# A change to a kernel

A Trainium2 kernel in raw Bass. Each change is traced through the code before it is run; then its result is given, and at the end why.

## The inputs

The reference program's inputs, by name, type and shape:

~~~text
L0_attn_x: float32 [4, 1024, 128]
L0_attn_ln1_w: float32 [128]
L0_attn_ln2_w: float32 [128]
L0_attn_w_in: float32 [256, 128]
L0_attn_w_gate: float32 [256, 128]
L0_attn_a_param: float32 [256]
L0_attn_w_a: float32 [256, 256]
L0_attn_w_out: float32 [128, 256]
L0_attn_w_mlp_gate: float32 [512, 128]
L0_attn_w_mlp_up: float32 [512, 128]
L0_attn_w_mlp_down: float32 [128, 512]
L0_ffn_gate_w: float32 [128, 8]
L0_ffn_Wg: float32 [8, 128, 352]
L0_ffn_Wu: float32 [8, 128, 352]
L0_ffn_Wd: float32 [8, 352, 128]
L0_ffn_Sg: float32 [128, 176]
L0_ffn_Su: float32 [128, 176]
L0_ffn_Sd: float32 [176, 128]
~~~

## The kernel

This version passes the check below. Parts that the changes do not touch are left out, as marked.

~~~python
from contextlib import ExitStack
import concourse.bass as bass
from concourse import mybir
F32 = mybir.dt.float32
F32R = mybir.dt.float32r
I32 = mybir.dt.int32
ALU = mybir.AluOpType
ACT = mybir.ActivationFunctionType
AX = mybir.AxisListType
P = 128
def gated_recurrent_moe_kernel(
    nc: bass.Bass,
    x: bass.AP,
    ln1_w: bass.AP,
    ln2_w: bass.AP,
    w_in: bass.AP,
    w_gate: bass.AP,
    a_param: bass.AP,
    w_a: bass.AP,
    w_out: bass.AP,
    w_mlp_gate: bass.AP,
    w_mlp_up: bass.AP,
# ... lines 23 to 31 left out
):
    BATCH, T, H = x.shape
    REC = w_in.shape[0]
    INTER = w_mlp_gate.shape[0]
    E, _, I = Wg.shape
    IS = Sg.shape[1]
    TOK = BATCH * T
    NT = TOK // P
    BT = 4
    BLK = BT * P
    NB = TOK // BLK
    RC = REC // P
    IC = INTER // P
    EC = -(-I // P)
    SC = -(-IS // P)
    IR = IS - P
    GATES = P // 2
    TILES = 2 * TOK // P + E - 1
    SLOTS = TILES * P
    LOOPED = (TILES - 2) // 8 * 8
    QT = NT // 4
    FRONT = 6
    RING = 8
    BLANKS = 7
    W = P + 2
    ROW = P + 2
    BIG = 3.0e38
    ROOM = 2 * NT * E + TILES * E + NT * (P + 6)
    assert NB == 8 and H == P and T % BLK == 0 and T // BLK == 2 and IC == 4 and RC == 2 and SC == 2 and IR <= GATES
    xt = x.rearrange("b (t p) d -> p (b t) d", p=P)
    ot = out.rearrange("b (t p) d -> p (b t) d", p=P)
    slots = nc.dram_tensor("slots", (SLOTS, ROW), F32, kind="Internal").ap()
    moved = nc.dram_tensor("moved", (2 * TOK + BLANKS * P, P), F32, kind="Internal").ap()
    with ExitStack() as ctx:
        def sb(name, shape, dt=F32):
            return ctx.enter_context(nc.sbuf_tensor(name, shape, dt))
        def sem(name):
            return ctx.enter_context(nc.semaphore(name))
        pair = [ctx.enter_context(nc.psum_tensor(f"pair{i}", [P, 2, 512], F32)) for i in range(3)]
        turned = ctx.enter_context(nc.psum_tensor("turned", [P, 512], F32))
        bytok = ctx.enter_context(nc.psum_tensor("bytok", [P, 512], F32))
# ... lines 73 to 85 left out
        NREC = 3 * RC
# ... lines 87 to 102 left out
        r1 = sb("r1", [P, NT])
        part_hi = sb("part_hi", [P, BLK], F32R)
        part_lo = sb("part_lo", [P, BLK], F32R)
        m1 = sb("m1", [P, NT])
        m2 = sb("m2", [P, NT])
# ... lines 108 to 122 left out
        h_tok = sb("h_tok", [P, BT, P])
        hT_hi = sb("hT_hi", [P, BLK], F32R)
        hT_lo = sb("hT_lo", [P, BLK], F32R)
        rec_room = sb("rec_room", [P, 3 * RC * BLK])
        x_in, t_gate, t_decay = (
            rec_room[:, n * RC * BLK : (n + 1) * RC * BLK].rearrange("p (c t) -> p c t", c=RC) for n in range(3)
        )
        act_room = sb("act_room", [P, (2 + IC + SC) * BLK])
        silu_b, mlp_act, sh_act = (
            act_room[:, a * BLK : b * BLK].rearrange("p (c t) -> p c t", t=BLK)
            for a, b in ((0, 2), (2, 2 + IC), (2 + IC, 2 + IC + SC))
        )
        decay = sb("decay", [P, RC, BLK])
        state = sb("state", [P, RC, BLK])
        square = rest = root = t_decay
        feed = x_in
        y = t_gate
        carry = sb("carry", [P, RC])
        results = sb("results", [P, 2 * NT * P])
        s_tok = results[:, 0 : NT * P].rearrange("p (t d) -> p t d", d=P)
        shared = results[:, NT * P :].rearrange("p (t d) -> p t d", d=P)
        blank = results[:, 3 * BLK : 3 * BLK + BLANKS * ROW].rearrange("p (k d) -> p k d", d=ROW)
        raw_up = results[:, 5 * BLK : 5 * BLK + 2 * 2 * I].rearrange("p (e i) -> p e i", e=2)
        assert BLANKS * ROW <= 2 * BLK and 2 * 2 * I <= 3 * BLK
        ssq = sb("ssq", [P, BT])
        rms2 = sb("rms2", [P, BT])
        r2 = sb("r2", [P, BT])
        h2_tok = sb("h2_tok", [P, BT, P])
        squares = h2_tok
        h2_hi = sb("h2_hi", [P, BLK], F32R)
        h2_lo = sb("h2_lo", [P, BLK], F32R)
        xT = results[:, NT * P :].rearrange("p (b t) -> p b t", t=BLK)
        xe_hi = part_hi[:, 0 : 2 * P].rearrange("p (k d) -> p k d", d=P)
        xe_lo = part_lo[:, 0 : 2 * P].rearrange("p (k d) -> p k d", d=P)
        actT = rec_room[:, 0 : 2 * EC * P].rearrange("p (k d) -> p k d", k=2)
        silu_e = rec_room[:, 2 * RC * BLK : 2 * RC * BLK + 2 * I].rearrange("p (k d) -> p k d", k=2)
        y_tile = state[:, :, :].rearrange("p a b -> p (a b)")[:, 0 : 4 * P].rearrange("p (k d) -> p k d", d=P)
        act_e = sb("act_e", [P, 2, EC * P])
        def carve(base, at, shape):
            size = 1
            for n in shape[1:]:
                size *= n
            flat = base[:, at[0] : at[0] + size]
            at[0] += size
            assert at[0] <= base.shape[1]
            if len(shape) == 2:
                return flat
            if len(shape) == 3:
                return flat.rearrange("p (a b) -> p a b", b=shape[2])
            assert len(shape) == 5
            return flat.rearrange("p (a b c d) -> p a b c d", b=shape[2], c=shape[3], d=shape[4])
        rec_raw = [0]
        raw_rec = carve(rec_room, rec_raw, [P, 2 * RC, P])
        raw_a = carve(rec_room, rec_raw, [P, RC, REC])
        raw_out = carve(rec_room, rec_raw, [P, REC])
        raw_down = carve(rec_room, rec_raw, [P, INTER])
        wa_t = carve(rec_room, rec_raw, [P, RC, REC])
        act_raw = [0]
        raw_mlp = carve(act_room, act_raw, [P, 2 * IC, P])
        raw_shared = carve(act_room, act_raw, [P, 3 * P])
        room = sb("room", [P, ROOM])
        early = [0]
        rank_of = carve(room, early, [P, NT, E])
        tile_no = carve(room, early, [P, TILES, E])
        restart = carve(room, early, [P, E, NT])
        st6 = carve(room, early, [P, NT, 6])
        routing = [early[0]]
        x_sb = carve(room, early, [P, NT, P])
        logit = carve(room, routing, [P, NT, E])
        first = carve(room, routing, [P, NT, E])
        second = carve(room, routing, [P, NT, E])
        scratch = carve(room, routing, [P, NT, E])
        chosen = carve(room, routing, [P, E, NT])
        ranked = carve(room, routing, [P, 2, E * NT])
        ranks = ranked[:, 0, :].rearrange("p (e t) -> p e t", t=NT)
        count = ranked[:, 1, :].rearrange("p (e t) -> p e t", t=NT)
        steps = carve(room, routing, [P, E, NT])
        offset = carve(room, routing, [P, E, NT])
        slot = carve(room, routing, [P, E, NT])
        passed = carve(room, routing, [P, TILES, E])
        x_back = room[:, 0 : NT * P].rearrange("p (t d) -> p t d", d=P)
        last_results = wd_sb[:, :, :].rearrange("p e i -> p (e i)")[:, 0:BLK].rearrange("p (t d) -> p t d", d=P)
        x_tile = room[:, NT * P : NT * P + RING * W].rearrange("p (k d) -> p k d", d=W)
        x_loaded = [sem(f"x_loaded{b}") for b in range(NB)]
        rec_loaded = sem("rec_loaded")
        out_loaded = sem("out_loaded")
        small_loaded = sem("small_loaded")
        mlp_loaded = sem("mlp_loaded")
        shared_loaded = sem("shared_loaded")
        up_loaded = [sem(f"up_loaded{j}") for j in range(2)]
        down_loaded = sem("down_loaded")
        zeroed = sem("zeroed")
        pads_ready = sem("pads_ready")
        blank_step = sem("blank_step")
        blank_ready = sem("blank_ready")
        consts_ready = sem("consts_ready")
        const_step = sem("const_step")
        stats_done = sem("stats_done")
        std_done = sem("std_done")
        msq_done = sem("msq_done")
        rms1_done = sem("rms1_done")
        ranks_taken = sem("ranks_taken")
        xn_done = [sem(f"xn_done{b}") for b in range(NB)]
        shift_done = sem("shift_done")
        ap_half_done = sem("ap_half_done")
        r1_done = sem("r1_done")
        rstd_done = sem("rstd_done")
        wT_done = sem("wT_done")
        wT_taken = sem("wT_taken")
        waT_done = sem("waT_done")
        w_hi_done = sem("w_hi_done")
        w_lo_done = sem("w_lo_done")
        sh_hi_done = sem("sh_hi_done")
        sh_lo_done = sem("sh_lo_done")
        waT_taken = sem("waT_taken")
# ... lines 238 to 242 left out
        r2_done = sem("r2_done")
        product_done = sem("product_done")
        up_hi_done = sem("up_hi_done")
        up_lo_done = sem("up_lo_done")
# ... lines 247 to 272 left out
        t_gate_done = sem("t_gate_done")
        root_done = sem("root_done")
        y_done = sem("y_done")
        proj_done = sem("proj_done")
        mid_done = sem("mid_done")
        ssq_done = sem("ssq_done")
        rms2_done = sem("rms2_done")
        h2_done = sem("h2_done")
        h2T_done = sem("h2T_done")
        h2_hi_done = sem("h2_hi_done")
        h2_lo_done = sem("h2_lo_done")
        silu_done = sem("silu_done")
        sh_act_done = sem("sh_act_done")
        mlp_act_done = sem("mlp_act_done")
        sh_out_done = sem("sh_out_done")
        shared_done = sem("shared_done")
        mlp_out_done = sem("mlp_out_done")
        s_done = sem("s_done")
        tile_loaded = [sem(f"tile_loaded{i}") for i in range(RING)]
        eT_done = sem("eT_done")
        e_hi_done = sem("e_hi_done")
        e_lo_done = sem("e_lo_done")
        e_up_done = sem("e_up_done")
        e_silu_done = sem("e_silu_done")
        e_act_done = sem("e_act_done")
        e_actT_done = sem("e_actT_done")
        e_copy_done = sem("e_copy_done")
        e_down_done = sem("e_down_done")
        e_out_done = sem("e_out_done")
        tile_back = [sem(f"tile_back{i}") for i in range(RING)]
        added = [sem(f"added{f}") for f in range(NB)]
        x_again = sem("x_again")
        silu_f_done = sem("silu_f_done")
        final_done = sem("final_done")
        last_loaded = sem("last_loaded")
        last_step = sem("last_step")
        out_stored = sem("out_stored")
        GROUPS = [(0, 2 * RC), (2 * RC, NREC), (NREC, NREC + IC), (NREC + IC, NREC + 2 * IC)]
        PAIRS = 3 + SC + IC
        assert PAIRS % 3 == 0
        block = ctx.enter_context(nc.Block())
        @block.sync
        def _(sp):
            def load_x(b):
                sp.dma_start(x_sb[:, b * BT : (b + 1) * BT, :], xt[:, b * BT : (b + 1) * BT, :]).then_inc(x_loaded[b], 16)
            for b in range(4):
                load_x(b)
            sp.dma_start(ln1[:, :], ln1_w.rearrange("(p o) -> p o", o=1)).then_inc(small_loaded, 16)
            sp.dma_start(ln2[:, :], ln2_w.rearrange("(p o) -> p o", o=1)).then_inc(small_loaded, 16)
            for c in range(RC):
                sp.dma_start(ap_sb[:, c : c + 1], a_param[c * P : (c + 1) * P].rearrange("(p o) -> p o", o=1)).then_inc(
                    small_loaded, 16
                )
            sp.dma_start(raw_router[:, :], gate_w).then_inc(small_loaded, 16)
            for b in range(4, NB):
                load_x(b)
            sp.dma_start(raw_out[:, :], w_out).then_inc(out_loaded, 16)
            sp.dma_start(raw_down[:, :], w_mlp_down).then_inc(out_loaded, 16)
            sp.dma_start(raw_mlp[:, 0:IC, :], w_mlp_gate.rearrange("(c p) h -> p c h", p=P)).then_inc(mlp_loaded, 16)
            sp.dma_start(raw_mlp[:, IC:, :], w_mlp_up.rearrange("(c p) h -> p c h", p=P)).then_inc(mlp_loaded, 16)
            sp.wait_ge(pads_ready, 2)
            for src, at in ((Sg[:, 0:P], 0), (Su[:, 0:P], P), (Su[:, P:], 2 * P), (Sg[:, P:], 2 * P + GATES)):
                sp.dma_start(raw_shared[:, at : at + src.shape[1]], src).then_inc(shared_loaded, 16)
            sp.dma_start(sd_sb[:, 0, :], Sd[0:P, :]).then_inc(shared_loaded, 16)
            sp.dma_start(sd_sb[0:IR, 1, :], Sd[P:IS, :]).then_inc(shared_loaded, 16)
            def load_up(e):
                sp.dma_start(raw_up[:, e % 2, 0:I], Wg[e]).then_inc(up_loaded[e % 2], 16)
                sp.dma_start(raw_up[:, e % 2, I:], Wu[e]).then_inc(up_loaded[e % 2], 16)
            for e in range(2):
                load_up(e)
            for c in range(EC):
                n = min(P, I - c * P)
                sp.dma_start(
                    wd_sb[0:n, :, c * P : (c + 1) * P], Wd[:, c * P : c * P + n, :].rearrange("e i h -> i e h")
                ).then_inc(down_loaded, 16)
            sp.wait_ge(blank_ready, 1)
            for t in range(0, TILES, BLANKS):
                n = min(BLANKS, TILES - t)
                sp.dma_start(slots[t * P : (t + n) * P, :].rearrange("(k p) d -> p k d", p=P),
                             blank[:, 0:n, :]).then_inc(zeroed, 16)
            for e in range(2, E):
                sp.wait_ge(up_lo_done, e - 1)
                load_up(e)
            sp.wait_ge(experts_known, 1)
            sp.dma_start(x_back[:, :, :], xt[:, :, :]).then_inc(x_again, 16)
            def load_tile(t):
                sp.dma_start(x_tile[:, t % RING, 0:ROW], slots[t * P : (t + 1) * P, :]).then_inc(tile_loaded[t % RING], 16)
            for c in range(2):
                for h in range(2):
                    sp.wait_ge(scattered[c][h], 16 * NT // 2)
            for t in range(RING):
                load_tile(t)
            for t in range(RING, TILES):
                sp.wait_ge(tile_back[t % RING], 16 * (t // RING))
                load_tile(t)
            def store(t0, t1):
                sp.dma_start(ot[:, t0:t1, :], shared[:, t0:t1, :]).then_inc(out_stored, 16)
            for f in range(NB - 1):
                sp.wait_ge(final_done, f + 1)
                store(f * BT, (f + 1) * BT)
            for h in range(2):
                sp.wait_ge(final_done, NB + h)
                store((NB - 1) * BT + h * BT // 2, (NB - 1) * BT + (h + 1) * BT // 2)
            sp.wait_ge(out_stored, 16 * (NB + 1))
        @block.gpsimd
        def _(pool):
            pool.memset(act_e[:, :, :], 0.0).then_inc(blank_step, 1)
            pool.memset(blank[:, :, :], 0.0).then_inc(blank_step, 1)
            pool.wait_ge(blank_step, 2)
            pool.iota(blank[:, :, P].bitcast(I32), pattern=[[P, BLANKS]], base=2 * TOK,
                      channel_multiplier=1).then_inc(blank_ready, 1)
            pool.iota(home, pattern=[[P, NT]], base=0, channel_multiplier=1).then_inc(home_moved, 1)
            pool.memset(ident[:, :], 0.0).then_inc(const_step, 1)
            pool.memset(ones[:, :], 1.0).then_inc(const_step, 1)
            pool.memset(below[:, :], 1.0).then_inc(const_step, 1)
            pool.memset(rank_of[:, :, :], 0.0).then_inc(const_step, 1)
            pool.memset(raw_shared[:, 2 * P :], 0.0).then_inc(pads_ready, 1)
            pool.memset(wd_sb[:, :, (EC - 1) * P :], 0.0).then_inc(pads_ready, 1)
            pool.wait_ge(const_step, 4)
            pool.affine_select(
                out=ident[:, :], in_=ident[:, :], compare_op=ALU.not_equal, fill=1.0, base=0,
                pattern=[[-1, P]], channel_multiplier=1,
            ).then_inc(consts_ready, 1)
            pool.affine_select(
                out=below[:, :], in_=below[:, :], compare_op=ALU.is_gt, fill=0.0, base=0,
                pattern=[[1, P]], channel_multiplier=-1,
            ).then_inc(consts_ready, 1)
            pool.iota(rank_of[:, :, :], pattern=[[0, NT], [-1, E]], base=E, channel_multiplier=0,
                      allow_small_or_imprecise_dtypes=True).then_inc(consts_ready, 1)
            pool.iota(tile_no[:, :, :], pattern=[[1, TILES], [0, E]], base=0, channel_multiplier=0,
                      allow_small_or_imprecise_dtypes=True).then_inc(consts_ready, 1)
            pool.memset(restart[:, :, :], 1.0).then_inc(const_step, 1)
            pool.memset(keep[:, :], 0.0).then_inc(const_step, 1)
            pool.wait_ge(const_step, 6)
            pool.memset(restart[:, :, 0:1], 0.0).then_inc(consts_ready, 1)
            pool.memset(keep[:, 1 : NB : 2], 1.0).then_inc(consts_ready, 1)
            def scatter(c, t):
                pool.indirect_dma_start(
                    slots, bass.IndirectOffsetOnAxis(ap=slot_i[:, c, t : t + 1], axis=0), xn[:, t, 0:ROW], None
                ).then_inc(scattered[c][t // (NT // 2)], 16)
# ... lines 413 to 420 left out
            for h in range(2):
                some = slice(h * NT // 2, (h + 1) * NT // 2)
                pool.wait_ge(scattered[0][h], 16 * NT // 2)
                pool.tensor_scalar(home[:, some], home[:, some], TOK, None, ALU.add).then_inc(home_moved, 1)
                pool.tensor_copy(weight[:, some], p2[:, some]).then_inc(home_moved, 1)
                pool.wait_ge(home_moved, 3 + 2 * h)
                for t in range(h * NT // 2, (h + 1) * NT // 2):
                    scatter(1, t)
            for t in range(TILES):
                pool.wait_ge(e_out_done, t + 4)
                pool.indirect_dma_start(
                    moved, bass.IndirectOffsetOnAxis(ap=x_tile[:, t % RING, P : P + 1].bitcast(I32), axis=0),
                    y_tile[:, t % 4, :], None
                ).then_inc(tile_back[t % RING], 16)
            def add_results(f, c):
                if c == 0:
                    pool.wait_ge(shared_done, f + 1)
                else:
                    pool.wait_ge(added[f], 16)
                pool.dma_start(
                    shared[:, f * BT : (f + 1) * BT, :],
                    moved[c * TOK + f * BLK : c * TOK + (f + 1) * BLK, :].rearrange("(t p) d -> p t d", p=P),
                    accum_op=ALU.add,
                ).then_inc(added[f], 16)
            for k in range(RING):
                pool.wait_ge(tile_back[k], 16 * -(-(TILES - k) // RING))
            for f in range(FRONT):
                add_results(f, 0)
            for f in range(FRONT):
                add_results(f, 1)
            pool.dma_start(
                last_results[:, :, :], moved[(NB - 1) * BLK : NB * BLK, :].rearrange("(t p) d -> p t d", p=P)
            ).then_inc(last_loaded, 16)
            for c in range(2):
                add_results(NB - 2, c)
            pool.wait_ge(last_loaded, 16)
            pool.dma_start(
                last_results[:, :, :], moved[TOK + (NB - 1) * BLK : TOK + NB * BLK, :].rearrange("(t p) d -> p t d", p=P),
                accum_op=ALU.add,
            ).then_inc(last_loaded, 16)
        @block.tensor
        def _(pe):
            def split_product(dst, c_hi, c_lo, m_hi, m_lo):
                pe.matmul(dst, c_hi, m_hi, start=True, stop=False)
                pe.matmul(dst, c_lo, m_hi, start=False, stop=False)
                return pe.matmul(dst, c_hi, m_lo, start=False, stop=True)
            banks = [pair[0][:, 0, :], pair[0][:, 1, :], pair[1][:, 0, :], pair[1][:, 1, :]]
            def turn_weights(bank, tiles):
                for c, tile in enumerate(tiles):
                    last = pe.transpose(bank[:, c * P : (c + 1) * P], tile, ident[:, :])
                return last
            def columns(ap, count):
                return [ap[:, c * P : (c + 1) * P] for c in range(count)]
            pe.wait_ge(consts_ready, 1)
            pe.wait_ge(rec_loaded, 16 * 3)
            turn_weights(turned, [raw_a[:, c, j * P : (j + 1) * P] for j in range(RC) for c in range(RC)]).then_inc(
                waT_done, 1
            )
            turn_weights(banks[0], [raw_rec[:, c, :] for c in range(2 * RC)]).then_inc(wT_done, 1)
            pe.wait_ge(waT_taken, 1)
            for j in range(RC):
                last = pe.matmul(banks[3][:, 0:REC], raw_rec[:, j, :], wa_t[:, j, :], start=(j == 0), stop=(j == RC - 1))
            last.then_inc(wT_done, 1)
            router_banks = (bytok, pair[2][:, 0, :])
            logits_ps = pair[2][:, 1, 0 : NT * E].rearrange("p (t e) -> p t e", e=E)
            def turn_x(b):
                pe.wait_ge(xn_done[b], 1)
                if b >= 2:
                    pe.wait_ge(router_xT_taken, b - 1)
                for k in range(BT):
                    last = pe.transpose(router_banks[b % 2][:, k * P : (k + 1) * P], xn[:, b * BT + k, 0:P], ident[:, :])
                last.then_inc(router_xT_done, 1)
            def logits(b):
                pe.wait_ge(router_xT_taken, b + 1)
                for k in range(BT):
# ... lines 496 to 498 left out
            def turn_h(b):
                pe.wait_ge(h_done, b + 1)
                for k in range(BT):
                    last = pe.transpose(turned[:, k * P : (k + 1) * P], h_tok[:, k, :], ident[:, :])
                last.then_inc(hT_done, 1)
            def rec_chunk(n, c):
                w = (2 * RC, 0, RC)[n] + c
                return split_product(pair[n][:, c, :], w_hi[:, w, :], w_lo[:, w, :], hT_hi[:, :], hT_lo[:, :])
# ... lines 507 to 521 left out
            def shared_up(b, ahead):
                pe.wait_ge(xT_lo_done, b + 1)
                for c in range(SC):
                    pe.wait_ge((t_decay_done, x_in_done)[c], b + 1 + min(ahead, 1))
                    for g in range(2 - c):
                        cols = slice((2 * c + g) * P, (2 * c + g + 1) * P)
                        last = split_product(pair[c][:, g, :], sh_hi[:, cols], sh_lo[:, cols], part_hi[:, :],
                                             part_lo[:, :])
# ... lines 530 to 535 left out
            def shared_down(b):
                pe.wait_ge(sh_act_done, b * SC + SC)
                pe.wait_ge(s_done, b + 1)
                for c in range(SC):
                    rows = (P, IR)[c]
                    for k in range(BT):
                        last = pe.matmul(bytok[:, k * P : (k + 1) * P], sh_act[0:rows, c, k * P : (k + 1) * P],
                                         sd_sb[0:rows, c, :], start=(c == 0 and k == 0), stop=(c == SC - 1),
                                         skip_group_check=True)
                last.then_inc(sh_out_done, 1)
# ... lines 546 to 561 left out
            def mlp_down(b, alone=False, middle=None):
                if alone:
                    pe.wait_ge(last_step, 1)
                else:
                    pe.wait_ge(mid_done, b + 2)
# ... lines 567 to 583 left out
            def run_block(b, ahead=2, before=1, projected=0):
                if not projected:
                    project(b)
                after = b if before else None
                if not before:
                    pe.wait_ge(wT_taken, 2)
                if ahead:
                    pe.wait_ge(hT_lo_done, b + 2)
                    rec_pair(0, after)
                if not before:
                    pe.wait_ge(w_lo_done, 4)
                if ahead:
                    rec_pair(1, after)
                if not before:
                    rank_tokens()
                if ahead:
                    rec_pair(2, after)
                if not before:
                    pe.wait_ge(sh_lo_done, 1)
                    pe.wait_ge(ranks_taken, 1)
                if before and not ahead:
                    mlp_down(b - 1)
                shared_up(b, ahead)
                if before and ahead:
                    mlp_down(b - 1, middle=lambda: turn_h2(b))
                else:
                    turn_h2(b)
                mlp_up(b, ahead)
# ... lines 612 to 643 left out
            def e_turn(i, j):
                pe.wait_ge(tile_loaded[j % RING], i * 16 + (j // RING + 1) * 16)
                pe.transpose(turned[:, 0:P], x_tile[:, j % RING, 0:P], ident[:, :]).then_inc(eT_done, 1)
# ... lines 647 to 686 left out
            def e_step(i, j):
                e_up(i, j + 1)
                e_down(i, j - 1)
                e_turn_act(i, j)
# ... lines 691 to 707 left out
        def _(act):
            def root_of_variance(n):
                act.wait_ge(stats_done, n + 1)
                some = slice(n * QT, (n + 1) * QT)
                act.activation(std[:, some], mv[:, some, 1], ACT.Sqrt, bias=tiny[:, 0:1]).then_inc(std_done, 1)
            def root_of_mean_square(n):
                act.wait_ge(msq_done, n + 1)
                some = slice(n * QT, (n + 1) * QT)
                act.activation(rms1[:, some], msq[:, some], ACT.Sqrt, bias=tiny[:, 1:2]).then_inc(rms1_done, 1)
            def take(dst, src, scale=1.0):
                return act.activation(dst.rearrange("p a b -> p (a b)"), src, ACT.Copy, scale=scale)
            def take_x(b):
                act.wait_ge(router_xT_done, b + 1)
                act.activation(xT[:, b, :], (bytok[:, :], pair[2][:, 0, :])[b % 2], ACT.Copy).then_inc(router_xT_taken, 1)
            def h_hi(b):
                act.wait_ge(hT_done, b + 1)
                act.activation(hT_hi[:, :], turned[:, :], ACT.Copy).then_inc(hT_hi_done, 1)
            def weight_hi(n, src, ln):
                c0, c1 = GROUPS[n]
                act.activation(w_hi[:, c0:c1, :].rearrange("p a b -> p (a b)"), src, ACT.Copy,
                               scale=ln[:, 0:1]).then_inc(w_hi_done, 1)
            def up_weight_hi(b, j):
                act.wait_ge(up_loaded[j], b * 32)
                act.activation(up_hi[:, bass.ds(b * 2 + (j - 2), 1), :].rearrange("p a b -> p (a b)"), raw_up[:, j, :],
                               ACT.Copy).then_inc(up_hi_done, 1)
# ... lines 733 to 773 left out
            def rec_x_in(q):
                act.wait_ge(pair_done, q + 2)
                act.activation(x_in[:, :, :], pair[1][:, :, :], ACT.Copy).then_inc(x_in_done, 1)
            def rec_gate(q):
                act.wait_ge(pair_done, q + 3)
                act.activation(t_gate[:, :, :], pair[2][:, :, :], ACT.Tanh, scale=0.5).then_inc(t_gate_done, 1)
            def rec_root(b):
                act.wait_ge(rest_done, b + 1)
                act.activation(root[:, :, :], rest[:, :, :], ACT.Sqrt, bias=tiny[:, 2:3]).then_inc(root_done, 1)
            def mid_squares(b):
                act.wait_ge(mid_done, b + 1)
                for k in range(BT):
                    act.activation(squares[:, k, :], s_tok[:, b * BT + k, :], ACT.Square,
                                   accum_out=ssq[:, k : k + 1]).then_inc(ssq_done, 1)
            def mid_root(b):
                act.wait_ge(ssq_done, b * BT + BT)
                act.activation(rms2[:, :], ssq[:, :], ACT.Sqrt, bias=tiny[:, 1:2], scale=1.0 / H).then_inc(rms2_done, 1)
# ... lines 791 to 805 left out
            def silu_final(f):
                act.wait_ge(added[f], 32)
                rows = shared[:, f * BT : (f + 1) * BT, :]
                act.activation(rows, rows, ACT.Silu).then_inc(silu_f_done, 1)
            def take_shared(b):
                act.wait_ge(sh_out_done, b + 1)
                act.activation(shared[:, bass.ds(b * BT, BT), :].rearrange("p t d -> p (t d)"), bytok[:, :],
                               ACT.Copy).then_inc(shared_done, 1)
            def run_block(b, ahead=2, first=0, split=0):
                q = b * PAIRS + 3
                if not first:
                    block_x_hi(b)
                mid_squares(b)
                if ahead:
                    rec_decay(b + 1, q)
                if ahead:
                    rec_x_in(q)
                if first:
                    experts_gap()
                mid_root(b)
                if ahead:
                    rec_root(b + 1)
                for n in range(SC):
                    take_silu(b, n, q + 3 * min(ahead, 1) + n)
                    if n == 0:
                        act.wait_ge(h2T_done, b + 1)
                        act.activation(h2_hi[:, :], turned[:, :], ACT.Copy).then_inc(h2_hi_done, 1)
                        if ahead:
                            rec_gate(q)
                if not ahead:
                    for f in range(2, 4):
                        silu_final(f)
                for n in range(SC, SC + IC):
                    if split and n >= SC + 2:
                        up_weight_hi(b, n - (SC + 2))
                    if ahead == 1 and n == SC + IC - 1:
                        silu_final(0)
                    take_silu(b, n, q + 3 * min(ahead, 1) + n)
                    if n == SC + 1:
                        if ahead:
                            take_shared(b)
                        else:
                            for f in range(4, NB - 1):
                                silu_final(f)
                        if ahead > 1:
                            h_hi(b + 2)
# ... lines 852 to 871 left out
            def experts_gap():
                act.wait_ge(gap_done, 1)
                act.activation(egap[:, :], gap[:, :], ACT.Exp).then_inc(egap_done, 1)
# ... lines 875 to 879 left out
            def e_hi(i, j):
                act.wait_ge(eT_done, i * RING + (j + 1))
                act.activation(xe_hi[:, j % 2, :], turned[:, 0:P], ACT.Copy).then_inc(e_hi_done, 1)
# ... lines 883 to 887 left out
            def e_copy(i, j):
                act.wait_ge(e_actT_done, i * RING + (j + 1))
                act.activation(actT[:, j % 2, :], pair[2][:, 0, 0 : EC * P], ACT.Copy).then_inc(e_copy_done, 1)
# ... lines 891 to 897 left out
            def e_step(i, j):
                e_hi(i, j + 2)
                e_silu(i, j + 1)
                e_copy(i, j)
# ... lines 902 to 914 left out
            run_block(NB - 1, ahead=0)
            act.wait_ge(last_step, 1)
            act.activation(shared[:, NT - BT :, :], shared[:, NT - BT :, :], ACT.Silu).then_inc(silu_f_done, 1)
        @block.vector
        def _(dve):
            def flat(ap):
                return ap.rearrange("p a b -> p (a b)")
            def each(ap):
                return ap.unsqueeze(2).to_broadcast([P, NT, E])
# ... lines 924 to 935 left out
            def scales(n):
                some = slice(n * QT, (n + 1) * QT)
                dve.wait_ge(std_done, n + 1)
                dve.reciprocal(rstd[:, some], std[:, some]).then_inc(rstd_done, 1)
# ... lines 940 to 945 left out
            def h_scales(n):
                some = slice(n * QT, (n + 1) * QT)
                dve.wait_ge(rms1_done, n + 1)
                dve.reciprocal(r1[:, some], rms1[:, some]).then_inc(r1_done, 1)
# ... lines 950 to 954 left out
            def x_lo(b):
                dve.wait_ge(xT_hi_done, b + 1)
                dve.tensor_tensor(part_lo[:, :], xT[:, bass.ds(b, 1), :].rearrange("p b t -> p (b t)"),
                                  part_hi[:, :].bitcast(F32), ALU.subtract).then_inc(xT_lo_done, 1)
# ... lines 959 to 974 left out
            def make_h(b):
                for k in range(BT):
                    t = b * BT + k
                    last = dve.tensor_scalar(h_tok[:, k, :], xn[:, t, 0:P], r1[:, bass.ds(t, 1)], None, ALU.mult)
                last.then_inc(h_done, 1)
            def h_lo(b):
                dve.wait_ge(hT_hi_done, b + 1)
                dve.tensor_tensor(hT_lo[:, :], turned[:, :], hT_hi[:, :].bitcast(F32), ALU.subtract).then_inc(
                    hT_lo_done, 1
                )
            def make_decay(b):
                dve.wait_ge(t_decay_done, b + 1)
                dve.tensor_scalar(decay[:, :, :], t_decay[:, :, :], 0.5, 0.5, ALU.mult, ALU.add).then_inc(decay_done, 1)
            def make_square(b):
                dve.wait_ge(decay_done, b + 1)
                dve.tensor_tensor(square[:, :, :], decay[:, :, :], decay[:, :, :], ALU.mult).then_inc(square_done, 1)
            def make_rest(b):
                dve.wait_ge(square_done, b + 1)
                dve.tensor_scalar(rest[:, :, :], square[:, :, :], -1.0, 1.0, ALU.mult, ALU.add).then_inc(rest_done, 1)
            def make_feed(b):
                dve.wait_ge(x_in_done, b + 1)
                dve.wait_ge(root_done, b + 1)
                dve.tensor_tensor(feed[:, :, :], root[:, :, :], x_in[:, :, :], ALU.mult).then_inc(feed_done, 1)
            def scan(b):
                dve.wait_ge(feed_done, b + 1)
                dve.wait_ge(carry_done, b + 1)
                for c in range(RC):
                    dve.tensor_tensor_scan(state[:, c, :], decay[:, c, :], feed[:, c, :], carry[:, c : c + 1],
                                           ALU.mult, ALU.add).then_inc(scan_done, 1)
            def make_y(b):
                dve.wait_ge(t_gate_done, b + 1)
                dve.wait_ge(scan_done, b * RC + RC)
                dve.tensor_scalar(carry[:, :], state[:, :, BLK - 1], keep[:, bass.ds(b + 1, 1)], None,
                                  ALU.mult).then_inc(carry_done, 1)
                dve.scalar_tensor_tensor(out=flat(y[:, :, :]), in0=flat(t_gate[:, :, :]), scalar=1.0,
                                         in1=flat(state[:, :, :]), op0=ALU.add, op1=ALU.mult).then_inc(y_done, 1)
            def tokens(ap, b):
                return ap[:, bass.ds(b * BT, BT), :].rearrange("p t d -> p (t d)")
            def middle(b):
                dve.wait_ge(proj_done, b + 1)
                dve.tensor_tensor(s_tok[:, bass.ds(b * BT, BT), :], bytok[:, :].rearrange("p (t d) -> p t d", d=P),
                                  xn[:, bass.ds(b * BT, BT), 0:P], ALU.add).then_inc(mid_done, 1)
            def make_h2(b):
                dve.wait_ge(rms2_done, b + 1)
                dve.reciprocal(r2[:, :], rms2[:, :]).then_inc(r2_done, 1)
                dve.wait_ge(r2_done, b + 1)
                for k in range(BT):
                    last = dve.tensor_scalar(h2_tok[:, k, :], s_tok[:, b * BT + k, :], r2[:, k : k + 1], None, ALU.mult)
                last.then_inc(h2_done, 1)
            def make_h2_lo(b):
# ... lines 1025 to 1028 left out
            def shared_act(b, c):
                dve.wait_ge(silu_done, b * (SC + IC) + (c + 1))
                rows = (P, IR)[c]
                dve.tensor_tensor(sh_act[0:rows, c, :], silu_b[0:rows, c, :], pair[c][0:rows, 1 - c, :],
                                  ALU.mult).then_inc(sh_act_done, 1)
            def mlp_product(b, j):
                n = SC + j
                dve.wait_ge(silu_done, b * (SC + IC) + (n + 1))
                dve.tensor_tensor(mlp_act[:, j, :], silu_b[:, n % 2, :], pair[n % 3][:, 1, :], ALU.mult).then_inc(
                    mlp_act_done, 1
                )
            def make_s(b):
                dve.wait_ge(mlp_out_done, b + 1)
                dve.tensor_tensor(tokens(s_tok, b), bytok[:, :], tokens(s_tok, b), ALU.add).then_inc(s_done, 1)
            step = [0]
            def routed(ins):
                step[0] += 1
                ins.then_inc(route_step, 1)
            def follow():
                dve.wait_ge(route_step, step[0])
            def take_logits():
                dve.wait_ge(logits_done, NB)
                dve.tensor_copy(flat(logit[:, :, :]), pair[2][:, 1, 0 : NT * E]).then_inc(logits_taken, 1)
# ... lines 1052 to 1056 left out
            def mark_top(top):
                follow()
                routed(dve.tensor_tensor(scratch[:, :, :], logit[:, :, :], each(top[:, :]), ALU.is_equal))
            def rank_marks():
                follow()
                routed(dve.tensor_tensor(scratch[:, :, :], scratch[:, :, :], rank_of[:, :, :], ALU.mult))
            def best_mark():
                follow()
                routed(dve.tensor_reduce(best[:, :], scratch[:, :, :], AX.X, ALU.max))
            def pick(one_hot):
                follow()
                routed(dve.tensor_tensor(one_hot[:, :, :], scratch[:, :, :], each(best[:, :]), ALU.is_equal))
            def drop_first():
                follow()
                routed(dve.scalar_tensor_tensor(out=logit[:, :, :], in0=first[:, :, :], scalar=-BIG,
                                                in1=logit[:, :, :], op0=ALU.mult, op1=ALU.add))
            def both_choices():
                follow()
                dve.tensor_tensor(chosen[:, :, :].rearrange("p e t -> p t e"), first[:, :, :], second[:, :, :],
                                  ALU.add).then_inc(chosen_done, 1)
                dve.tensor_tensor(gap[:, :], m2[:, :], m1[:, :], ALU.subtract).then_inc(gap_done, 1)
            def take_ranks():
                dve.wait_ge(ranks_done, 1)
                dve.tensor_copy(flat(ranked[:, :, :]), turned[:, :]).then_inc(ranks_taken, 1)
            def expert_totals():
                dve.wait_ge(ranks_taken, 1)
                routed(dve.tensor_reduce(total[:, :], count[:, :, :], AX.X, ALU.add))
            def count_steps():
                routed(dve.tensor_copy(steps[:, :, 1:], count[:, :, 0 : NT - 1]))
            def round_up():
                follow()
                routed(dve.tensor_scalar(total_i[:, :], total[:, :], float(P - 1), None, ALU.add))
            def whole_tiles():
                follow()
                routed(dve.tensor_scalar(tiles_i[:, :], total_i[:, :], 7, None, ALU.logical_shift_right))
            def float_tiles():
                follow()
                routed(dve.tensor_copy(tiles[:, :], tiles_i[:, :]))
            def tile_ends():
                follow()
                routed(dve.tensor_tensor_scan(tiles_to[:, :], ones[:, 0:E], tiles[:, :], 0.0, ALU.mult, ALU.add))
            def tile_starts():
                follow()
                routed(dve.tensor_tensor(tiles_from[:, :], tiles_to[:, :], tiles[:, :], ALU.subtract))
            def first_steps():
                follow()
                routed(dve.tensor_scalar(steps[:, :, 0], tiles_from[:, :], float(P), None, ALU.mult))
            def offsets():
                follow()
                routed(dve.tensor_tensor_scan(flat(offset[:, :, :]), flat(restart[:, :, :]), flat(steps[:, :, :]), 0.0,
                                              ALU.mult, ALU.add))
            def add_ranks():
                follow()
                routed(dve.tensor_tensor(slot[:, :, :], offset[:, :, :], ranks[:, :, :], ALU.add))
            def mark_slots(one_hot):
                follow()
                routed(dve.tensor_tensor(scratch[:, :, :], one_hot[:, :, :],
                                         slot[:, :, :].rearrange("p e t -> p t e"), ALU.mult))
            def sum_slots(c):
                follow()
                routed(dve.tensor_reduce(slot_f[:, c, :], scratch[:, :, :], AX.X, ALU.add))
            def whole_slots():
                follow()
                dve.tensor_copy(slot_i[:, :, :], slot_f[:, :, :]).then_inc(slots_known, 1)
            def share_sum():
                dve.wait_ge(egap_done, 1)
                routed(dve.tensor_scalar(esum[:, :], egap[:, :], 1.0, None, ALU.add))
            def first_share():
                follow()
                routed(dve.reciprocal(weight, esum[:, :]))
            def second_share():
                follow()
                dve.tensor_tensor(p2[:, :], egap[:, :], weight, ALU.mult).then_inc(weights_ready, 1)
            def tiles_passed():
                routed(dve.tensor_tensor(passed[:, :, :], tile_no[:, :, :],
                                         tiles_to[:, :].unsqueeze(1).to_broadcast([P, TILES, E]), ALU.is_ge))
            def count_passed():
                follow()
                routed(dve.tensor_reduce(expert_f[:, :], passed[:, :, :], AX.X, ALU.add))
            def last_expert():
                follow()
                dve.tensor_scalar(expert_i[:, :], expert_f[:, :], float(E - 1), None, ALU.min).then_inc(
                    experts_known, 1
                )
            def gate(f):
                rows = slice(f * BT, (f + 1) * BT)
                dve.wait_ge(silu_f_done, f + 1)
                dve.wait_ge(s_done, f + 2)
                dve.tensor_tensor(shared[:, rows, :], shared[:, rows, :], s_tok[:, rows, :], ALU.mult).then_inc(
                    product_done, 1
                )
            def add_x(f):
                rows = slice(f * BT, (f + 1) * BT)
                dve.wait_ge(product_done, f + 1)
                dve.wait_ge(x_again, 16)
                dve.tensor_tensor(shared[:, rows, :], shared[:, rows, :], x_back[:, rows, :], ALU.add).then_inc(
                    final_done, 1
                )
            def run_block(b, ahead=2, before=1, state_free=None, split=0):
                x_lo(b)
                middle(b)
                if not ahead:
                    gate(1)
                    add_x(1)
                if ahead:
                    make_decay(b + 1)
                    make_square(b + 1)
                if ahead:
                    make_rest(b + 1)
                make_h2(b)
                if not ahead:
                    make_s(b - 1)
                if ahead:
                    make_feed(b + 1)
                shared_act(b, 0)
                make_h2_lo(b)
                if state_free:
                    state_free()
                if ahead:
                    scan(b + 1)
                shared_act(b, 1)
                if before and ahead:
                    make_s(b - 1)
                if ahead > 1:
                    make_h(b + 2)
                if not ahead:
                    gate(2)
                    add_x(2)
                mlp_product(b, 0)
                if ahead:
                    make_y(b + 1)
                if not ahead:
                    gate(3)
                mlp_product(b, 1)
                if not ahead:
                    add_x(3)
                    last_shared()
                    gate(4)
                    add_x(4)
                if ahead > 1:
                    h_lo(b + 2)
                for j in range(2, IC):
                    if split:
                        up_weight_lo(b, j - 2)
                    if not ahead and j == IC - 1:
                        gate(5)
                    mlp_product(b, j)
            dve.memset(carry[:, :], 0.0).then_inc(carry_done, 1)
            dve.engine_nop().then_inc(s_done, 1)
            dve.engine_nop().then_inc(e_out_done, 3)
            dve.engine_nop().then_inc(e_act_done, 1)
            dve.engine_nop().then_inc(e_copy_done, 2)
            statistics(0)
            statistics(1)
            scales(0)
            normalise(0)
            h_scales(0)
            dve.wait_ge(r1_done, 1)
            dve.wait_ge(xn_done[0], 1)
            make_h(0)
            scales(1)
            normalise(1)
            weight_lo(0, pair[0][:, 0, :], ln1)
            weight_lo(1, pair[1][:, 1, 0:REC], ln1)
            statistics(2)
            h_lo(0)
            scales(2)
            statistics(3)
            scales(3)
            normalise(6)
            dve.wait_ge(small_loaded, 16 * (3 + RC))
            dve.tensor_scalar(ap_half[:, :], ap_sb[:, :], 0.5, None, ALU.mult).then_inc(ap_half_done, 1)
            h_scales(1)
# ... lines 1230 to 1302 left out
            def e_lo(i, j):
                dve.wait_ge(e_hi_done, i * RING + (j + 1))
                dve.tensor_tensor(xe_lo[:, j % 2, :], turned[:, 0:P], xe_hi[:, j % 2, :].bitcast(F32),
                                  ALU.subtract).then_inc(e_lo_done, 1)
# ... lines 1307 to 1315 left out
                    dve.wait_ge(tile_back[(j - 4) % RING], i * 16 + ((j - 4) // RING + 1) * 16)
                dve.tensor_scalar(y_tile[:, j % 4, :], pair[2][:, 1, 0:P], x_tile[:, j % RING, P + 1 : P + 2], None,
                                  ALU.mult).then_inc(e_out_done, 1)
            e_lo(0, 0)
            e_lo(0, 1)
            e_act(0, 0)
            e_lo(0, 2)
            e_act(0, 1)
            def e_step(i, j):
                e_lo(i, j + 2)
                e_act(i, j + 1)
                e_out(i, j - 1)
            for j in range(1, RING):
                e_step(0, j)
            with dve.Fori(1, LOOPED // RING) as i:
                for j in range(RING):
                    e_step(i, j)
            for t in range(LOOPED, TILES):
                if t + 2 < TILES:
                    e_lo(0, t + 2)
                if t + 1 < TILES:
                    e_act(0, t + 1)
                e_out(0, t - 1)
            e_out(0, TILES - 1)
            def last_shared():
                dve.wait_ge(sh_out_done, NB)
                dve.wait_ge(last_loaded, 32)
                dve.tensor_tensor(shared[:, NT - BT :, :], bytok[:, :].rearrange("p (t d) -> p t d", d=P),
                                  last_results[:, :, :], ALU.add).then_inc(last_step, 1)
            def tiles_stored():
                for k in range(RING):
                    dve.wait_ge(tile_back[k], 16 * -(-(TILES - k) // RING))
            run_block(NB - 2, ahead=1, state_free=tiles_stored)
            gate(0)
            add_x(0)
            run_block(NB - 1, ahead=0)
            add_x(5)
            gate(NB - 2)
            add_x(NB - 2)
            last = slice(NT - BT, NT)
            dve.wait_ge(silu_f_done, NB)
            dve.tensor_tensor(s_tok[:, last, :], s_tok[:, last, :], shared[:, last, :], ALU.mult).then_inc(last_step, 1)
            dve.wait_ge(last_step, 2)
            dve.tensor_tensor(s_tok[:, last, :], s_tok[:, last, :], x_back[:, last, :], ALU.add).then_inc(last_step, 1)
            dve.wait_ge(mlp_out_done, NB)
            for h in range(2):
                part = slice(NT - BT + h * BT // 2, NT - BT + (h + 1) * BT // 2)
                mlp = bytok[:, h * BLK // 2 : (h + 1) * BLK // 2].rearrange("p (t d) -> p t d", d=P)
                dve.tensor_tensor(shared[:, part, :], mlp, shared[:, part, :], ALU.mult).then_inc(last_step, 1)
                dve.wait_ge(last_step, 4 + h)
                dve.tensor_tensor(shared[:, part, :], shared[:, part, :], s_tok[:, part, :], ALU.add).then_inc(
                    final_done, 1
                )
    return nc
_INS = [
    "L0_attn_x", "L0_attn_ln1_w", "L0_attn_ln2_w", "L0_attn_w_in", "L0_attn_w_gate", "L0_attn_a_param", "L0_attn_w_a",
    "L0_attn_w_out", "L0_attn_w_mlp_gate", "L0_attn_w_mlp_up", "L0_attn_w_mlp_down", "L0_ffn_gate_w", "L0_ffn_Wg",
    "L0_ffn_Wu", "L0_ffn_Wd", "L0_ffn_Sg", "L0_ffn_Su", "L0_ffn_Sd",
]
_OUTS = [((4, 1024, 128), "float32")]
def kernel(**inputs):
    import numpy as _np
    import concourse.bacc as _bacc
    from concourse import mybir as _mybir
    from concourse.bass_utils import run_bass_kernel_spmd as _run
    nc = _bacc.Bacc("TRN2", target_bir_lowering=False, num_devices=1)
    arrays, args = {}, []
    for name in _INS:
        a = _np.ascontiguousarray(inputs[name])
        arrays[f"in_{name}_dram"] = a
        args.append(nc.dram_tensor(f"in_{name}_dram", a.shape, _mybir.dt.from_np(a.dtype), kind="ExternalInput").ap())
    for i, (shape, dtype) in enumerate(_OUTS):
        dt = _mybir.dt.from_np(_np.dtype(dtype))
        args.append(nc.dram_tensor(f"out_{i}_dram", shape, dt, kind="ExternalOutput").ap())
    gated_recurrent_moe_kernel(nc, *args)
    r = _run(nc, [arrays], core_ids=[0])
    got = tuple(r.results[0][f"out_{i}_dram"] for i in range(len(_OUTS)))
    return got[0]
~~~

## The check

Each version is built for the chip and then run in the instruction-level simulator with its race detector on. The run must end, and the outputs must be finite and agree with the reference within bounds. A version can fail by a data race, a semaphore race, a deadlock, NaN or inf, wrong values, a read of memory that it has not written, or a refusal by the build. The simulator fills memory that was never written with NaN and refuses most reads of bytes that still belong to an earlier tile.

## Change 1, to the kernel above

~~~diff
--- before.py
+++ after.py
@@ -200,7 +200,7 @@
         offset = carve(room, routing, [P, E, NT])
         slot = carve(room, routing, [P, E, NT])
         passed = carve(room, routing, [P, TILES, E])
-        x_back = room[:, 0 : NT * P].rearrange("p (t d) -> p t d", d=P)
+        x_back = room[:, 0 : BLK].rearrange("p (t d) -> p t d", d=P)
         last_results = wd_sb[:, :, :].rearrange("p e i -> p (e i)")[:, 0:BLK].rearrange("p (t d) -> p t d", d=P)
         x_tile = room[:, NT * P : NT * P + RING * W].rearrange("p (k d) -> p k d", d=W)
         x_loaded = [sem(f"x_loaded{b}") for b in range(NB)]
@@ -304,6 +304,8 @@
         x_again = sem("x_again")
         silu_f_done = sem("silu_f_done")
         final_done = sem("final_done")
+        prefilled = sem("prefilled")
+        out_added = sem("out_added")
         last_loaded = sem("last_loaded")
         last_step = sem("last_step")
         out_stored = sem("out_stored")
@@ -354,7 +356,9 @@
                 sp.wait_ge(up_lo_done, e - 1)
                 load_up(e)
             sp.wait_ge(experts_known, 1)
-            sp.dma_start(x_back[:, :, :], xt[:, :, :]).then_inc(x_again, 16)
+            sp.dma_start(x_back[:, :, :], xt[:, NT - BT :, :]).then_inc(x_again, 16)
+            sp.dma_start(out[0 : BATCH - 1, :, :], x[0 : BATCH - 1, :, :]).then_inc(prefilled, 16)
+            sp.dma_start(out[BATCH - 1, 0 : BLK, :], x[BATCH - 1, 0 : BLK, :]).then_inc(prefilled, 16)
             def load_tile(t):
                 sp.dma_start(x_tile[:, t % RING, 0:ROW], slots[t * P : (t + 1) * P, :]).then_inc(tile_loaded[t % RING], 16)
             for c in range(2):
@@ -367,13 +371,10 @@
                 load_tile(t)
             def store(t0, t1):
                 sp.dma_start(ot[:, t0:t1, :], shared[:, t0:t1, :]).then_inc(out_stored, 16)
-            for f in range(NB - 1):
-                sp.wait_ge(final_done, f + 1)
-                store(f * BT, (f + 1) * BT)
             for h in range(2):
-                sp.wait_ge(final_done, NB + h)
+                sp.wait_ge(final_done, 1 + h)
                 store((NB - 1) * BT + h * BT // 2, (NB - 1) * BT + (h + 1) * BT // 2)
-            sp.wait_ge(out_stored, 16 * (NB + 1))
+            sp.wait_ge(out_stored, 32)
         @block.gpsimd
         def _(pool):
             pool.memset(act_e[:, :, :], 0.0).then_inc(blank_step, 1)
@@ -458,6 +459,12 @@
                 last_results[:, :, :], moved[TOK + (NB - 1) * BLK : TOK + NB * BLK, :].rearrange("(t p) d -> p t d", p=P),
                 accum_op=ALU.add,
             ).then_inc(last_loaded, 16)
+            pool.wait_ge(prefilled, 32)
+            for f in range(NB - 1):
+                pool.wait_ge(product_done, f + 1)
+                pool.dma_start(ot[:, f * BT : (f + 1) * BT, :], shared[:, f * BT : (f + 1) * BT, :],
+                               accum_op=ALU.add).then_inc(out_added, 16)
+            pool.wait_ge(out_added, 16 * (NB - 1))
         @block.tensor
         def _(pe):
             def split_product(dst, c_hi, c_lo, m_hi, m_lo):
@@ -1145,19 +1152,11 @@
                 dve.tensor_tensor(shared[:, rows, :], shared[:, rows, :], s_tok[:, rows, :], ALU.mult).then_inc(
                     product_done, 1
                 )
-            def add_x(f):
-                rows = slice(f * BT, (f + 1) * BT)
-                dve.wait_ge(product_done, f + 1)
-                dve.wait_ge(x_again, 16)
-                dve.tensor_tensor(shared[:, rows, :], shared[:, rows, :], x_back[:, rows, :], ALU.add).then_inc(
-                    final_done, 1
-                )
             def run_block(b, ahead=2, before=1, state_free=None, split=0):
                 x_lo(b)
                 middle(b)
                 if not ahead:
                     gate(1)
-                    add_x(1)
                 if ahead:
                     make_decay(b + 1)
                     make_square(b + 1)
@@ -1181,7 +1180,6 @@
                     make_h(b + 2)
                 if not ahead:
                     gate(2)
-                    add_x(2)
                 mlp_product(b, 0)
                 if ahead:
                     make_y(b + 1)
@@ -1189,10 +1187,8 @@
                     gate(3)
                 mlp_product(b, 1)
                 if not ahead:
-                    add_x(3)
                     last_shared()
                     gate(4)
-                    add_x(4)
                 if ahead > 1:
                     h_lo(b + 2)
                 for j in range(2, IC):
@@ -1347,16 +1343,14 @@
                     dve.wait_ge(tile_back[k], 16 * -(-(TILES - k) // RING))
             run_block(NB - 2, ahead=1, state_free=tiles_stored)
             gate(0)
-            add_x(0)
             run_block(NB - 1, ahead=0)
-            add_x(5)
             gate(NB - 2)
-            add_x(NB - 2)
             last = slice(NT - BT, NT)
             dve.wait_ge(silu_f_done, NB)
+            dve.wait_ge(x_again, 16)
             dve.tensor_tensor(s_tok[:, last, :], s_tok[:, last, :], shared[:, last, :], ALU.mult).then_inc(last_step, 1)
             dve.wait_ge(last_step, 2)
-            dve.tensor_tensor(s_tok[:, last, :], s_tok[:, last, :], x_back[:, last, :], ALU.add).then_inc(last_step, 1)
+            dve.tensor_tensor(s_tok[:, last, :], s_tok[:, last, :], x_back[:, :, :], ALU.add).then_inc(last_step, 1)
             dve.wait_ge(mlp_out_done, NB)
             for h in range(2):
                 part = slice(NT - BT + h * BT // 2, NT - BT + (h + 1) * BT // 2)
~~~

### Trace

1. The hunks, in order.
 - `x_back` shrinks from columns `0 : NT * P` of `room` (4096) to `0 : BLK` (512), which gives shape [128, 4, 128].
 - Semaphores `prefilled` and `out_added` are new.
 - SP loads only `xt[:, NT - BT :, :]` into `x_back`, and issues two DRAM to DRAM copies from `x` into `out`, each adding 16 to `prefilled`.
 - SP no longer stores blocks 0 to 6. Its final waits become `final_done` 1 and 2, then `out_stored` 32.
 - Pool gains a wait for `prefilled`, seven accumulating DMAs from `shared` into `ot` gated by `product_done`, and a wait on `out_added`.
 - DVE loses `add_x` and all its calls, with the `product_done` and `x_again` waits.
 - DVE gains `wait_ge(x_again, 16)` in the tail, and the last add reads all of `x_back`.

2. Shapes of `x_back`. The assert gives NB = 8 with BLK = 512, so TOK = 4096, NT = 32 and BT = 4. The source `xt[:, 28:32, :]` is [128, 4, 128], and `room[:, 0:512]` viewed as `(t d)` has the same shape. In the last add, `s_tok[:, 28:32, :]` and `x_back[:, :, :]` agree. `x_tile` still begins at `NT * P`, so there is no overlap.

3. Can the smaller load of `x_back` overwrite something still read? It begins after the same `sp.wait_ge(experts_known, 1)` and writes a subset of the bytes written before. The former block 0 slice of those columns was read only by `add_x`, which is gone. The new bytes hold x for tokens 28 to 31 of the t index, as the final add wants. No other reader of the name is printed.

4. Does the prefill cover exactly the blocks that accumulate? T is 1024 and each batch has 8 t indices. `out[0 : BATCH - 1]` covers batches 0, 1 and 2, so t = 0..23. `out[BATCH - 1, 0 : BLK, :]` covers t = 24..27. Blocks f = 0..6 are t = 0..27. For f = 0 the accumulate covers token rows 0..511, for f = 3 rows 1536..2047, for f = 6 rows 3072..3583. The last prefill covers rows 3072..3583 exactly. SP stores t = 28..29 and 30..31, rows 3584..4095. Every output row is thus written, and the accumulates, which read their destination, read only prefilled rows.

5. Is the accumulate ordered after the prefill? Both copies add 16 to `prefilled`, and nothing else adds. Pool runs `pool.wait_ge(prefilled, 32)` before its first accumulate. The Trainium skill's page on DMA says the data of a DMA has landed only when its full increment has arrived, and warns about two DMAs sharing one semaphore where a wait expects a partial total. Here 32 is the whole total, so an early share of the second copy cannot satisfy the wait for the first.

6. Does the same warning bite `out_added`? Seven DMAs may be in flight, each adding 16. The only wait is `pool.wait_ge(out_added, 16 * (NB - 1))`, which is 112 and the full sum. Their destinations are disjoint ranges of 512 rows, so no read-modify-write meets another. The SP stores touch other rows.

7. Is an accumulating DMA legal from SBUF to DRAM? The same page ties accumulation to the gpsimd path and speaks of accumulation in HBM as well as SBUF. Both sides are F32, so there is no cast. Each destination element is named once: partition p and t give row t*128 + p. The source and destination are [128, 4, 128]. The prefills issued by SP are plain same-dtype copies; `out[3, 0:512, :]` and `x[3, 0:512, :]` are both [512, 128]. Contiguous rows of 128 elements leave the descriptor count far below 65,535 per engine: even one engine per row run would see 3072.

8. Who writes `shared` before the accumulate reads it? For block f: two `add_results`, then `silu_final(f)` after `act.wait_ge(added[f], 32)`, then `gate(f)` after `silu_f_done`, which ends in `.then_inc(product_done, 1)`. The DVE gates come as gate(0), then 1, 2, 3, 4, 5 inside `run_block(NB - 1, ahead=0)`, then `gate(NB - 2)` = 6. So `product_done` = f + 1 means gate f is complete: 1 for block 0, 4 for block 3, 7 for block 6. No other printed increment touches it.

9. Does a later write hit `shared` while an accumulate reads it? After gate f, the writes left to `results` in that half, among them `silu_final` and `gate` of other blocks, `last_shared` and the tail, are all on blocks other than f. `xT` aliases `shared`, and `x_lo(7)` only reads block 7. Pool issues nothing more to blocks 0..6 of `shared` after the `add_results` calls.

10. Removed waits. Each `add_x(f)` held DVE until `product_done` f + 1 and `x_again`. What relied on that? `gate(f + 1)` uses other rows, so no read after write is left. Its `s_tok` input is guarded by `dve.wait_ge(s_done, f + 2)`: for f = 6 the value is 8, made of the initial nop plus `make_s(0..6)`. `last_shared` writes block 7, with its own `sh_out_done` and `last_loaded` waits. `mlp_product` uses other memory. For the tail, `s_tok[:, last, :]` was written by `middle(7)`; `make_h2(7)` waits for `rms2_done` 8, reached through ACT's `mid_done` wait, which orders both that write and the square reads ahead.

11. Tail counts. `last_step` becomes 1 from `last_shared`, 2 from the multiply, and DVE waits for 2 before adding `x_back`. The `x_again` wait stands before both instructions, so the DMA has landed. The add makes 3, the half multiplies make 4 and 5, and `wait_ge(last_step, 4 + h)` matches. `final_done` is now incremented only by the two half adds, so SP's `1 + h` meets 1 and 2, each for the half just finished. Two stores give 32 on `out_stored`.

12. Can the new Pool waits close a cycle? Pool reaches them after issuing every `add_results` and both `last_results` DMAs, so `added[6]` and `last_loaded` 32 do not depend on them. `last_shared` stands between gate(3) and gate(4); its 32 comes from DMAs issued earlier in the Pool queue. `prefilled` comes from SP after `experts_known`, already met before the tiles were loaded. DVE, ACT and PE never wait on `out_added` or `prefilled`. No cycle is left.

13. Values. The old result was shared*s + x in F32. The new one is the product added onto x in F32 by the DMA, an equivalent sum. Two semaphores are added; part of the list is left out. The inner parts of `mlp_down`, `take_silu`, `project` and others are left out, and the diff changes none of them.

14. Weighing. Coverage, counts, ordering and removed waits all close. The riskiest new access is the accumulate into `ot`, whose old contents must be x; `pool.wait_ge(prefilled, 32)` and `pool.wait_ge(product_done, f + 1)` close it. What remains is a possible builder restriction on accumulation into DRAM, which no printed line shows. The forecast is a pass.

Verdict before the run: it passes the check (chance of passing: 88 in 100).

### Result

The version passed the check. It also gave the right result on a Trainium2 chip.

## Why change 1 passed

A near version failed with a semaphore race:

~~~text
SemaphoreRace: SP (I-256) increments semaphore 243:out_stored from 112 to 128 and is not ordered after Pool (I-4304)'s wait for it >= 112, which can be met by Pool (I-822) (incremented it to 16), Pool (I-824) (incremented it to 32), Pool (I-826) (incremented it to 48), Pool (I-828) (incremented it to 64), Pool (I-830) (incremented it to 80), Pool (I-832) (incremented it to 96), Pool (I-834) (incremented it to 112) and also by Pool (I-824) (incremented it to 32), Pool (I-826) (incremented it to 48), Pool (I-828) (incremented it to 64), Pool (I-830) (incremented it to 80), Pool (I-832) (incremented it to 96), Pool (I-834) (incremented it to 112) and this update: on hardware the wait may pass a [cut]
~~~

From that version to this one:

~~~diff
--- before.py
+++ after.py
@@ -306,4 +306,5 @@
         final_done = sem("final_done")
         prefilled = sem("prefilled")
+        out_added = sem("out_added")
         last_loaded = sem("last_loaded")
         last_step = sem("last_step")
@@ -374,5 +375,5 @@
                 sp.wait_ge(final_done, 1 + h)
                 store((NB - 1) * BT + h * BT // 2, (NB - 1) * BT + (h + 1) * BT // 2)
-            sp.wait_ge(out_stored, 16 * (NB + 1))
+            sp.wait_ge(out_stored, 32)
         @block.gpsimd
         def _(pool):
@@ -463,5 +464,6 @@
                 pool.wait_ge(product_done, f + 1)
                 pool.dma_start(ot[:, f * BT : (f + 1) * BT, :], shared[:, f * BT : (f + 1) * BT, :],
-                               accum_op=ALU.add).then_inc(out_stored, 16)
+                               accum_op=ALU.add).then_inc(out_added, 16)
+            pool.wait_ge(out_added, 16 * (NB - 1))
         @block.tensor
         def _(pe):
~~~

The place most easily broken is the count that says a set of DMAs has landed, because stores into the output now leave from two queues. In this version each total belongs to one queue. Pool's seven accumulates end in `.then_inc(out_added, 16)` and Pool waits for `16 * (NB - 1)`, 112, the full sum. SP's two stores add 32 to `out_stored`, and SP waits for 32, also the full sum.

In the near version the accumulates incremented `out_stored` as well. The message shows Pool (I-4304) waiting for it to reach 112, a wait that no printed line of the near version writes, and which the seven Pool increments can meet, or six of them plus SP (I-256). That wait could pass with one accumulate, the one that takes it to 16, still unfinished. The rule comes from the message: an increment ordered neither after a wait nor after the increments that the wait counts must not be able to help meet it. The Trainium skill's DMA page gives the same hazard for DMAs in flight that share a semaphore.

The other risk is the accumulate reading its destination before x is there. `pool.wait_ge(prefilled, 32)` waits for the full total of both prefills, and `pool.wait_ge(product_done, f + 1)` holds each block until its product is written. The message does not test that.

The trace in hindsight. The forecast was right. Steps 5, 6 and 8 decide it: full totals on `prefilled` and `out_added`, and `product_done` from 1 to 7. Step 6 names the hazard for several DMAs on `out_added`, but not the separation from SP's `out_stored` that the near version lacked; step 11 counts that semaphore as two stores, 32.

Step 9 holds: `x_lo` reads `xT[:, bass.ds(b, 1), :]`, which for b = 7 is block 7 alone.

The pass settles the doubt in step 14 about the builder and accumulation into DRAM. Step 13 rested on left-out lines for the helpers.

To carry over. When a change makes a second queue issue DMAs that signal completion, check that each wait names the full total of its semaphore, or that every increment it leaves out is ordered after the wait or after the increments it counts, and that no unordered increment from the other queue can stand in for a missing one.
